# A change to a kernel

A Trainium2 kernel in Tile for eight cores. Each change is traced through the code before it is run; then its result is given, and at the end why.

## The inputs

From the reference program:

~~~python
kernel_name = 'mk_seq_postln_d1_jaxref_r4_12b041'
~~~

The reference program's inputs, by name, type and shape, before any split over the cores:

~~~text
L0_attn_x: bfloat16 [4, 1024, 512]
L0_attn_Wq: bfloat16 [512, 512]
L0_attn_Wk: bfloat16 [512, 32]
L0_attn_Wv: bfloat16 [512, 32]
L0_attn_Wo: bfloat16 [512, 512]
L0_attn_bo: bfloat16 [512]
L0_ffn_gate_w: bfloat16 [512, 1536]
L0_ffn_up_w: bfloat16 [512, 1536]
L0_ffn_down_w: bfloat16 [1536, 512]
L0_ffn_gate_scale: bfloat16 [1536]
L0_ffn_up_scale: bfloat16 [1536]
L0_ffn_down_scale: bfloat16 [512]
~~~

## The kernel

This version passes the check below.

~~~python
from contextlib import ExitStack
import numpy as np
import ml_dtypes
import concourse.bass as bass
import concourse.tile as tile
from concourse import mybir
BF = mybir.dt.bfloat16
F32 = mybir.dt.float32
U16 = mybir.dt.uint16
ALU = mybir.AluOpType
ACT = mybir.ActivationFunctionType
AX = mybir.AxisListType
BIG = -1.0e9
GROUPS = [list(range(8))]
def input_shard_spec():
    return {
        "L0_attn_x": (("core_a", "core_b"), None, None),
        "L0_ffn_gate_w": ("core_a", ("core_b", "hbm")),
        "L0_ffn_up_w": ("core_a", ("core_b", "hbm")),
        "L0_ffn_down_w": (("core_b", "hbm"), "core_a"),
        "L0_ffn_gate_scale": (("core_b", "hbm"),),
        "L0_ffn_up_scale": (("core_b", "hbm"),),
        "L0_ffn_down_scale": ("core_a",),
    }
def _bf(a):
    return np.ascontiguousarray(np.asarray(a, np.float32).astype(ml_dtypes.bfloat16))
def _tables():
    pos = np.arange(-128, 1024).astype(np.float32)
    inv = np.exp(-np.log(np.float32(10000.0)) * (np.arange(0, 16, 2).astype(np.float32) / 16))
    th = pos[None, :] * inv.astype(np.float32)[:, None]
    cos = np.ones((32, 1152), np.float32)
    sin = np.zeros((32, 1152), np.float32)
    cos[0:8] = np.cos(th)
    cos[8:16] = np.cos(th)
    sin[0:8] = -np.sin(th)
    sin[8:16] = np.sin(th)
    cs = np.stack([np.tile(cos, (4, 1)), np.tile(sin, (4, 1))], axis=1)
    swap = np.zeros((128, 128), np.float32)
    for p in range(128):
        d = p % 32
        q = p + 8 if d < 8 else (p - 8 if d < 16 else p)
        swap[q, p] = 1.0
    ident = np.eye(128, dtype=np.float32)
    r = np.arange(32)
    low = np.where(r[:, None] <= r[None, :], BIG, 0.0)
    high = np.where(r[:, None] > r[None, :], BIG, 0.0)
    strips = np.tile(np.concatenate([low.T, high.T], axis=1), (4, 1))
    win0 = np.zeros((2, 128, 4, 160), np.float32)
    for h in range(2):
        for t in range(4):
            w = np.zeros((32, 160), np.float32)
            w[:, 0:32] = low.T
            w[:, 128:160] = high.T
            if h == 0:
                w[:, : 128 - 32 * t] = BIG
            win0[h, :, t] = np.tile(w, (4, 1))
    eye32 = np.tile(np.eye(32, dtype=np.float32), (4, 1))
    blk = np.zeros((128, 4), np.float32)
    for t in range(4):
        blk[32 * t:32 * t + 32, t] = 1.0
    first = np.concatenate([ident, swap, blk, strips, eye32], axis=1)
    dyn = np.transpose(win0, (1, 0, 2, 3)).reshape(128, -1)
    return _bf(cs.reshape(128, -1)), _bf(first), _bf(dyn)
LATENCY = {"PE": 200, "ACT": 200, "DVE": 150, "POOL": 120, "EXT": 0, "DMA": 0}
ORDER = """
zp fi x0 xp0 wk wk4 xT0 x1 xp1 x2 xp2 xT1 w0 xT2 mag0 k0 cs0 rawk0 qa0 rpk0 cosk0 sink0 wq q0 wv k0T qs0 w1 mag1
v0 rawq0 dy rpq0 cosq0 va0 x3 x4 sinq0 xp3 vb0 bo xT3 q0T xp4 sc qm0 S2 xT4 qa1 cs1 S0 m2 w2 k256 sc2 m0 q1
rawk256 qs1 mag2 e0 rpk256 wo cosk256 sink256 qa2 e2 qm1 f0 S3 k256T v1 m3 rawq1 f2 gu va1 cosq1 rpq1 xb0 wgu e3
S1 sinq1 q2 q1T vb1 p0 m1 S6 rawq2 f3 m6 q3 e1 cosq2 p3 rpq2 p2 f1 pl0 qs2 S4 rawq3 p1 m4 pv00 rpq3 pv01 on00
qm2 e4 on01 ot00 e6 f4 ot01 dn S7 sinq3 xb1 y0 p4 m7 xb2 sinq2 e7 f6 S5 st0 wdn cosq3 p6 m5 f7 rs0 q3T e5 q2T
S12 xb3 p7 m12 x10 S8 pl1 f5 e12 xq0 m8 xt0 p5 S9 e8 pv10 m9 pv11 g0000 on10 g0001 e9 S11 on11 f8 g0010 m11 p8
g0011 f9 th00 S10 ot11 e11 f12 gg00 g0200 m10 g0201 g0210 uu00 p9 g0211 e10 g0500 h00 ot10 f11 g0501 p11 g0510
th02 g0511 pl2 uu02 f10 th05 S13 gg02 uu05 S15 gg05 p12 h02 g0300 p10 m13 y1 h05 e13 m15 pv20 st1 g0301 e15
g0310 g0311 g0400 on20 rs1 g0401 th03 g0410 ot20 uu03 pv21 gg03 x11 g0411 on21 S14 th04 g0100 h03 f13 uu04 gg04
xq1 g0101 h04 xt1 p13 g0110 g0111 m14 z00 th01 ot21 e14 g1000 gg01 y2 uu01 pl3 g1001 h01 g1010 st2 z01 z02 rs2
z03 z04 x12 z05 xq2 zs0 g1011 xt2 g1400 g1401 th10 g1410 uu10 zr0 g1411 gg10 f14 h10 th14 g2300 ob0 uu14 g2301
p14 g2310 gg14 g2311 out0 f15 h14 th23 bc0 g2000 p15 uu23 g2001 gg23 g2010 g2011 h23 g2500 th20 g2501 uu20 g2510
gg20 g2511 h20 pv30 th25 g2100 uu25 g2101 gg25 bw0 g2110 h25 g2111 on30 g2400 th21 g2401 ot30 uu21 so0 g2410
gg21 g2411 pv31 h21 th24 g2200 uu24 g2201 gg24 g2210 h24 g2211 on31 z20 th22 ot31 uu22 gg22 z21 h22 g1300 z22
z23 z24 z25 g1301 zs2 g1310 g1311 y3 th13 uu13 zr2 gg13 ob2 g1100 g1101 g1110 h13 out2 st3 z10 bc2 g1111 g1200
rs3 th11 g1201 uu11 g1210 gg11 g1211 x13 h11 g1500 z11 th12 xq3 uu12 gg12 g1501 bw2 xt3 g1510 h12 g1511 z12 th15
so2 uu15 z13 gg15 h15 z14 z15 g3100 zs1 g3101 g3110 g3111 g3500 th31 zr1 g3501 uu31 g3510 gg31 g3511 ob1 g3000
th35 g3001 uu35 g3010 gg35 out1 g3011 h35 g3400 bc1 h31 th30 g3401 uu30 g3410 gg30 g3411 h30 g3200 th34 g3201
uu34 g3210 gg34 g3211 h34 g3300 th32 g3301 uu32 g3310 gg32 bw1 g3311 h32 z30 th33 uu33 gg33 z31 so1 h33 z32 z33
z34 z35 zs3 zr3 ob3 out3 bc3 bw3 so3
"""
class Plan:
    def __init__(self, slots):
        self.ops, self.names, self.slots = [], {}, slots
    def add(self, name, eng, cost, deps, fn, prio, alloc=None, until=None, at=0, more=()):
        alloc = ([(alloc, until)] if alloc else []) + list(more)
        self.names[name] = len(self.ops)
        self.ops.append(dict(name=name, eng=eng, cost=cost, deps=deps, fn=fn, prio=prio, alloc=alloc, at=at))
    def order(self, slack=150):
        ops, idx = self.ops, self.names
        n = len(ops)
        deps = [[idx[d] for d in o["deps"]] for o in ops]
        users = [[] for _ in range(n)]
        for i, ds in enumerate(deps):
            for d in ds:
                users[d].append(i)
        left = [len(ds) for ds in deps]
        at = [o["at"] for o in ops]
        until = [[(tag, [idx[x] for x in us]) for tag, us in o["alloc"]] for o in ops]
        fin, start, free = [None] * n, [None] * n, {}
        held = {t: [] for t in self.slots}
        ready = {i for i in range(n) if left[i] == 0}
        for _ in range(n):
            first, cand = {}, []
            for i in sorted(ready):
                o = ops[i]
                t = max(at[i], free.get(o["eng"], 0))
                for tag, _ in until[i]:
                    ends, busy = [], 0
                    for us in held[tag]:
                        if any(fin[x] is None for x in us):
                            busy += 1
                        else:
                            ends.append(max(fin[x] + LATENCY[ops[x]["eng"]] for x in us))
                    k = self.slots[tag]
                    if busy >= k:
                        t = None
                        break
                    over = busy + len(ends) - k
                    if over >= 0:
                        t = max(t, sorted(ends)[over])
                if t is None:
                    continue
                cand.append((t, o["prio"], i))
                e = o["eng"]
                first[e] = min(first.get(e, t), t)
            if not cand:
                raise RuntimeError([ops[i]["name"] for i in ready])
            pick = None
            for e in ("PE", "ACT", "DVE", "POOL", "EXT", "DMA"):
                if e not in first:
                    continue
                t0 = first[e]
                c = min((x for x in cand if ops[x[2]]["eng"] == e and x[0] <= t0 + slack), key=lambda x: (x[1], x[0], x[2]))
                if pick is None or c[0] < pick[0]:
                    pick = c
            t, _, i = pick
            o = ops[i]
            start[i], fin[i] = t, t + o["cost"]
            if o["eng"] != "EXT":
                free[o["eng"]] = fin[i]
            for tag, us in until[i]:
                held[tag] = [h for h in held[tag] if any(fin[x] is None or fin[x] + 400 > t for x in h)] + [us]
            ready.remove(i)
            for u in users[i]:
                same = ops[u]["eng"] == o["eng"]
                at[u] = max(at[u], fin[i] + (60 if same else LATENCY[o["eng"]]))
                left[u] -= 1
                if left[u] == 0:
                    ready.add(u)
        return sorted(range(n), key=lambda i: (start[i], i)), start, fin
def kernel(tc, ins, outs):
    nc = tc.nc
    out = outs[0]
    x = ins["L0_attn_x"]
    cs_np, fi_np, dy_np = _tables()
    cs_d = nc.inline_tensor(cs_np, name="cs_tab")
    fi_d = nc.inline_tensor(fi_np, name="fi_tab")
    dy_d = nc.inline_tensor(dy_np, name="dy_tab")
    NDY = dy_np.shape[1] // 2
    pid = nc.sync.partition_id()
    half = pid % 2
    with (
        tc.sbuf_pool(name="const", bufs=1) as cp,
        tc.sbuf_pool(name="work", bufs=2) as wp,
        tc.sbuf_pool(name="small", bufs=3) as sp,
        tc.psum_pool(name="psS", bufs=2) as psS,
        tc.psum_pool(name="psA", bufs=2) as psA,
        tc.psum_pool(name="psF", bufs=2) as psF,
        ExitStack() as stack,
    ):
        nhalf = cp.tile([128, 1], F32, name="nhalf")
        nc.gpsimd.memset(nhalf[:], -0.5)
        warm = cp.tile([128, 1], F32, name="warm")
        nc.gpsimd.memset(warm[:], 1.0)
        warm2 = cp.tile([128, 1], F32, name="warm2")
        nc.gpsimd.tensor_tensor(warm2[:], warm[:], nhalf[:], op=ALU.pow)
        warm3 = cp.tile([128, 1], F32, name="warm3")
        nc.scalar.activation(warm3[:], warm[:], ACT.Exp)
        zero = cp.tile([128, 512], BF, name="zero")
        nc.vector.memset(zero[:], 0.0)
        zp = psA.tile([128, 512], F32, name="zp", tag="A")
        xs = cp.tile([128, 5, 512], BF, name="xs")
        x0 = x[0]
        fi = cp.tile([128, 356], BF, name="fi")
        wk = cp.tile([128, 4, 32], BF, name="wk")
        wq = cp.tile([128, 4, 512], BF, name="wq")
        cs = cp.tile([128, 2, 640], BF, name="cs")
        wraw = cp.tile([128, 2304], BF, name="wraw")
        scl = cp.tile([128, 1024], BF, name="scl")
        dy = cp.tile([128, NDY], BF, name="dy")
        wv = cp.tile([128, 4, 32], BF, name="wv")
        wo = cp.tile([128, 4, 512], BF, name="wo")
        bo = cp.tile([128, 512], BF, name="bo")
        cs_v = cs_d[:, :].rearrange("p (a t) -> p a t", a=2)
        nc.scalar.dma_start(out=fi[:], in_=fi_d[:, :])
        nc.scalar.dma_start(out=wk[:], in_=ins["L0_attn_Wk"].rearrange("(c p) o -> p c o", p=128))
        nc.scalar.dma_start(out=wraw[:, 0:768].rearrange("p (c i) -> p c i", c=2),
                            in_=ins["L0_ffn_gate_w"].rearrange("(c p) i -> p c i", p=128))
        nc.scalar.dma_start(out=wq[:], in_=ins["L0_attn_Wq"].rearrange("(c p) o -> p c o", p=128))
        nc.sync.dma_start(out=xs[:, 0, :], in_=x0[bass.ds(half * 384, 128), :])
        nc.sync.dma_start(
            out=xs[:, 1:3, :], in_=x0[bass.ds(half * 512, 256), :].rearrange("(n p) c -> p n c", p=128))
        nc.sync.dma_start(out=cs[:, :, 0:256], in_=cs_v[:, :, bass.ds(half * 512, 256)])
        nc.scalar.dma_start(out=wraw[:, 768:1536].rearrange("p (c i) -> p c i", c=2),
                            in_=ins["L0_ffn_up_w"].rearrange("(c p) i -> p c i", p=128))
        nc.sync.dma_start(out=wv[:], in_=ins["L0_attn_Wv"].rearrange("(c p) o -> p c o", p=128))
        nc.sync.dma_start(out=dy[:], in_=dy_d[:, bass.ds(half * NDY, NDY)])
        nc.sync.dma_start(
            out=xs[:, 3:5, :], in_=x0[bass.ds(half * 512 + 256, 256), :].rearrange("(n p) c -> p n c", p=128))
        nc.sync.dma_start(out=bo[:], in_=ins["L0_attn_bo"][:].partition_broadcast(128))
        nc.sync.dma_start(out=scl[:, 0:384], in_=ins["L0_ffn_gate_scale"][:].partition_broadcast(128))
        nc.sync.dma_start(out=scl[:, 384:768], in_=ins["L0_ffn_up_scale"][:].partition_broadcast(128))
        nc.sync.dma_start(out=cs[:, :, 256:640], in_=cs_v[:, :, bass.ds(half * 512 + 256, 384)])
        nc.sync.dma_start(out=wraw[:, 1536:2304].rearrange("p (c i) -> p c i", c=3),
                          in_=ins["L0_ffn_down_w"].rearrange("(c p) i -> p c i", p=128))
        nc.sync.dma_start(out=scl[:, 768:1024], in_=ins["L0_ffn_down_scale"][:].partition_broadcast(128))
        wo_v = ins["L0_attn_Wo"].rearrange("(g2 u h2 d) o -> h2 g2 d u o", g2=2, u=4, h2=2)
        for h2 in range(2):
            for g2 in range(2):
                j = 2 * h2 + g2
                nc.sync.dma_start(out=wo[32 * j:32 * j + 32], in_=wo_v[h2, g2])
        ident, swap, blkb = fi[:, 0:128], fi[:, 128:256], fi[:, 256:260]
        strips = fi[:, 260:324].rearrange("p (a k) -> p a k", a=2)
        eye32 = fi[:, 324:356]
        win0 = dy[:].rearrange("p (t k) -> p t k", t=4)
        blk = cp.tile([128, 4], F32, name="blk")
        nc.vector.tensor_copy(blk[:], blkb)
        every = cp.tile([128, 4, 8, 512], BF, name="every")
        wgu = cp.tile([128, 8, 1536], BF, name="wgu")
        wdn = cp.tile([128, 8, 768], BF, name="wdn")
        cc = stack.enter_context(tc.collective(replica_groups=GROUPS, shared_outs=[wgu[:], wdn[:], every[:]], sems=7))
        xT = cp.tile([128, 4, 640], BF, name="xT")
        T = {}
        def xpose(n):
            T["xp", n] = pt = psF.tile([128, 4, 128], BF, name="pt", tag="F")
            for c in range(4):
                nc.tensor.transpose(pt[:, c, :], xs[:, n, c * 128:(c + 1) * 128], ident)
        def xevac(n, eng):
            eng(xT[:, :, n * 128:(n + 1) * 128], T["xp", n][:])
        wk4 = cp.tile([128, 4, 4, 32], BF, name="wk4")
        kT = cp.tile([128, 640], BF, name="kT")
        qT = cp.tile([128, 4, 4, 128], BF, name="qT")
        va = cp.tile([128, 17, 33], BF, name="va")
        vb = cp.tile([128, 4, 4, 33], BF, name="vb")
        def kproj(a, n):
            T["k", a] = kp = psF.tile([128, 512], F32, name="kp", tag="F")
            for c in range(4):
                nc.tensor.matmul(kp[:, 0:n], lhsT=wk4[:, c].rearrange("p a b -> p (a b)"),
                                 rhs=xT[:, c, a:a + n], start=(c == 0), stop=(c == 3))
        def qproj(b):
            T["q", b] = qp = psF.tile([128, 512], F32, name="qp", tag="F")
            s = slice(128 + 128 * b, 256 + 128 * b)
            for g in range(4):
                for c in range(4):
                    nc.tensor.matmul(qp[:, 128 * g:128 * g + 128], lhsT=wq[:, c, g * 128:(g + 1) * 128], rhs=xT[:, c, s],
                                     start=(c == 0), stop=(c == 3), skip_group_check=True)
        def r_raw(key, n, scale):
            T[key, "raw"] = raw = sp.tile([128, n], BF, name=f"raw{n}")
            nc.scalar.activation(raw[:], T[key][:, 0:n], ACT.Copy, scale=scale)
        def r_swap(key, n):
            T[key, "rp"] = rp = psF.tile([128, 512], F32, name="rp", tag="F")
            nc.tensor.matmul(rp[:, 0:n], lhsT=swap, rhs=T[key, "raw"][:], start=True, stop=True)
        def r_view(key, a):
            return a if key[0] == "k" else a.rearrange("p (g t) -> p g t", g=4)
        def r_tab(key, k, n):
            if key[0] == "k":
                return cs[:, k, key[1]:key[1] + n]
            b = key[1]
            return cs[:, k, 128 + 128 * b:256 + 128 * b].unsqueeze(1).to_broadcast([128, 4, 128])
        def r_cos(key, n, eng):
            T[key, "t1"] = t1 = sp.tile([128, n], BF, name=f"t1{n}")
            eng.tensor_tensor(r_view(key, t1[:]), r_view(key, T[key, "raw"][:]), r_tab(key, 0, n), op=ALU.mult)
        def r_sin(key, n):
            T[key, "t2"] = t2 = sp.tile([128, n], BF, name=f"t2{n}")
            nc.vector.tensor_tensor(r_view(key, t2[:]), r_view(key, T[key, "rp"][:, 0:n]), r_tab(key, 1, n), op=ALU.mult)
        def r_add(key, n):
            dst = kT[:, key[1]:key[1] + n] if key[0] == "k" else qT[:, key[1]]
            nc.vector.tensor_tensor(dst, r_view(key, T[key, "t1"][:]), r_view(key, T[key, "t2"][:]), op=ALU.add)
        def vproj(k):
            T["v", k] = vp = psF.tile([128, 9, 32], F32, name="vp", tag="F")
            for w in range(9 * k, min(9 * k + 9, 17)):
                for c in range(4):
                    nc.tensor.matmul(vp[:, w - 9 * k, :], lhsT=xT[:, c, 32 * w:32 * w + 128], rhs=wv[:, c, :],
                                     start=(c == 0), stop=(c == 3), skip_group_check=True)
        def vevac(k):
            w1 = min(9 * k + 9, 17)
            nc.scalar.copy(va[:, 9 * k:w1, 0:32], T["v", k][:, 0:w1 - 9 * k, :])
        def vlow(k):
            for t in range(4):
                nc.gpsimd.tensor_scalar(vb[:, 2 * k:2 * k + 2, t, :], va[:, 8 * k:8 * k + 8:4, :], blk[:, t:t + 1], None,
                                        op0=ALU.mult)
        wsum = cp.tile([128, 2304], BF, name="wsum")
        wmag = cp.tile([128, 2304], BF, name="wmag")
        wmine = cp.tile([128, 2304], BF, name="wmine")
        def q_mag(k):
            s = slice(768 * k, 768 * k + 768)
            nc.vector.tensor_scalar(wmag[:, s].bitcast(U16), wraw[:, s].bitcast(U16), 0x7F80, None, op0=ALU.bitwise_and)
            nc.vector.tensor_scalar(wmag[:, s], wmag[:, s], 2.0 ** -6, 1.5 * 2.0 ** 4, op0=ALU.max, op1=ALU.mult)
        def q_add(k, eng):
            s = slice(768 * k, 768 * k + 768)
            eng.tensor_tensor(wsum[:, s], wraw[:, s], wmag[:, s], op=ALU.add)
        def q_sub(k, eng):
            s = slice(768 * k, 768 * k + 768)
            eng.tensor_tensor(wraw[:, s], wsum[:, s], wmag[:, s], op=ALU.subtract)
        def q_scale(k, eng):
            c = 3 if k == 2 else 2
            v = lambda t: t[:, 768 * k:768 * k + 768].rearrange("p (c i) -> p c i", c=c)
            sc = scl[:, 384 * k:384 * k + 768 // c]
            eng.tensor_tensor(v(wmine), v(wraw), sc.unsqueeze(1).to_broadcast([128, c, 768 // c]), op=ALU.mult)
        def send_weights(k):
            a, n, dst = ((0, 1536, wgu), (1536, 768, wdn))[k]
            i = cc.remote_dma_broadcast_einops(dst[:], wmine[:, a:a + n], remote_sem=cc.sems[k], repeat="R p f -> S p R f")
            cc.wait_inc(cc.sems[k], i, acquire=[dst[:]])
        xb = cp.tile([128, 4, 512], BF, name="xb")
        wgv = wgu[:].rearrange("p s (m c i) -> p s m c i", m=2, c=2)
        wdv = wdn[:].rearrange("p s (c i) -> p s c i", c=3)
        OT = cp.tile([128, 4, 4, 128], BF, name="OT")
        x1T = cp.tile([128, 4, 512], BF, name="x1T")
        x1 = cp.tile([128, 4, 512], BF, name="x1")
        hT = cp.tile([128, 12, 512], BF, name="hT")
        def a_scores(n):
            b, u = n // 4, n % 4
            gp, hp = u // 2, u % 2
            T["S", n] = S = psS.tile([128, 2, 512], F32, name="S", tag="S")
            Sv = S[:, :, 0:320].rearrange("p h (g k) -> p h g k", g=2)
            for g2 in range(2):
                for t in range(4):
                    w0 = 128 * b + 32 * t
                    for h2 in range(2):
                        h = 2 * hp + h2
                        H = slice(32 * h, 32 * h + 32)
                        nc.tensor.matmul(Sv[32 * t:32 * t + 32, h2, g2, :],
                                         lhsT=qT[H, b, gp + 2 * g2, 32 * t:32 * t + 32], rhs=kT[H, w0:w0 + 160],
                                         start=(g2 == 0), stop=False, tile_position=(32 * h, 32 * t),
                                         skip_group_check=True)
            for t in range(4):
                r = slice(32 * t, 32 * t + 32)
                for h2 in range(2):
                    h = 2 * hp + h2
                    H = slice(32 * h, 32 * h + 32)
                    if b == 0:
                        nc.tensor.matmul(Sv[r, h2], lhsT=eye32[H], rhs=win0[H, t].unsqueeze(1).to_broadcast([32, 2, 160]),
                                         start=False, stop=True, tile_position=(32 * h, 32 * t), skip_group_check=True)
                    else:
                        nc.tensor.matmul(
                            S[r, h2, 0:320].rearrange("p (g a k) -> p g a k", g=2, k=32)[:, :, 0:5:4, :],
                            lhsT=eye32[H], rhs=strips[H].unsqueeze(1).to_broadcast([32, 2, 2, 32]),
                            start=False, stop=True, tile_position=(32 * h, 32 * t), skip_group_check=True)
        def a_view(n):
            return T["S", n][:, :, 0:320].rearrange("p h (g k) -> p h g k", g=2)
        def a_max(n):
            T["nm", n] = nm = sp.tile([128, 4], F32, name="nm")
            nc.vector.tensor_reduce(nm[:].rearrange("p (h g) -> p h g", h=2), a_view(n), axis=AX.X, op=ALU.max,
                                    negate=True)
        def a_exp(n):
            if ("P", n // 4) not in T:
                T["P", n // 4] = wp.tile([128, 16, 160], BF, name="P")
            for j in range(4):
                nc.scalar.activation(T["P", n // 4][:, 4 * (n % 4) + j, :], a_view(n)[:, j // 2, j % 2, :], ACT.Exp,
                                     bias=T["nm", n][:, j:j + 1])
        def a_flip(n):
            T["f", n] = pt = psA.tile([128, 4, 128], BF, name="ptp", tag="A")
            for j in range(4):
                nc.tensor.transpose(pt[:, j, :], T["P", n // 4][:, 4 * (n % 4) + j, 32:160], ident)
        def a_evac(n, eng):
            if ("pm", n // 4) not in T:
                T["pm", n // 4] = wp.tile([128, 4, 4, 4, 32], BF, name="pm")
            eng(T["pm", n // 4][:, :, n % 4].rearrange("p t j q -> p j t q"),
                T["f", n][:].rearrange("p j (t q) -> p j t q", t=4))
        def a_low(b):
            T["pl", b] = pl = wp.tile([128, 16, 32], BF, name="pl")
            nc.vector.transpose(pl[:], T["P", b][:, :, 0:32])
        def a_pv(b, tp):
            T["ov", b, tp] = ov = psA.tile([128, 8, 33], F32, name="ov", tag="A")
            pm, pl = T["pm", b], T["pl", b]
            for t2 in range(2):
                t = 2 * tp + t2
                for g in range(4):
                    nc.tensor.matmul(ov[:, 4 * t2 + g, :], lhsT=pm[:, t, g].rearrange("p j q -> p (j q)"),
                                     rhs=va[:, 4 * b + t + 1, :], start=True, stop=False, skip_group_check=True)
                    nc.tensor.matmul(ov[:, 4 * t2 + g, :], lhsT=pl[:, 4 * g:4 * g + 4, :].rearrange("p h q -> p (h q)"),
                                     rhs=vb[:, b, t, :], start=False, stop=True, skip_group_check=True)
        def a_norm(b, tp):
            ov = T["ov", b, tp]
            rz = sp.tile([128, 8, 1], F32, name="rz")
            nc.vector.reciprocal(rz[:], ov[:, :, 32:33])
            T["on", b, tp] = on = sp.tile([128, 4, 2, 32], BF, name="on")
            nc.vector.tensor_tensor(on[:].rearrange("p g t d -> p t g d"),
                                    ov[:, :, 0:32].rearrange("p (t g) d -> p t g d", t=2),
                                    rz[:].rearrange("p (t g) o -> p t g o", t=2).to_broadcast([128, 2, 4, 32]),
                                    op=ALU.mult)
        def a_turn(b, tp):
            nc.vector.transpose(OT[:, b, :, 64 * tp:64 * tp + 64], T["on", b, tp][:].rearrange("p g t d -> p g (t d)"))
        def l_stat(key):
            stt = sp.tile([128, 6], F32, name="stt")
            nc.vector.bn_stats(stt[:], T[key][:])
            T[key, "mv"] = mv = sp.tile([128, 2], F32, name="mv")
            nc.vector.bn_aggr(mv[:], stt[:])
            T[key, "ve"] = ve = sp.tile([128, 1], F32, name="ve")
            nc.vector.tensor_scalar(ve[:], mv[:, 1:2], 1e-5, None, op0=ALU.add)
        def l_rstd(key, bias):
            mv, ve = T[key, "mv"], T[key, "ve"]
            T[key, "rs"] = rs = sp.tile([128, 1], F32, name="rs")
            nc.gpsimd.tensor_tensor(rs[:], ve[:], nhalf[:], op=ALU.pow)
            if bias:
                T[key, "nb"] = nb = sp.tile([128, 1], F32, name="nb")
                nc.gpsimd.tensor_scalar(nb[:], mv[:, 0:1], rs[:], -1.0, op0=ALU.mult, op1=ALU.mult)
        def o_proj(b):
            T["y", b] = yp = psA.tile([128, 512], F32, name="yp", tag="A")
            nc.tensor.matmul(yp[:], lhsT=ident, rhs=xb[:, b, :], start=True, stop=False)
            for g in range(4):
                nc.tensor.matmul(yp[:], lhsT=OT[:, b, g, :], rhs=wo[:, g, :], start=False, stop=(g == 3))
        def o_norm(b):
            k = ("y", b)
            nc.scalar.activation(x1[:, b, :], T[k][:], ACT.Identity, bias=T[k, "nb"][:], scale=T[k, "rs"][:])
        def o_pose(b):
            T["xt", b] = pt = psA.tile([128, 4, 128], BF, name="pt2", tag="A")
            for c in range(4):
                nc.tensor.transpose(pt[:, c, :], x1[:, b, c * 128:(c + 1) * 128], ident)
        def o_evac(b):
            nc.scalar.copy(x1T[:, :, b * 128:(b + 1) * 128], T["xt", b][:])
        def f_up(b, ip, m, i2):
            if (m, i2) == (0, 0):
                T["fp", b, ip] = psF.tile([128, 2, 2, 128], F32, name="fp", tag="F")
            fp = T["fp", b, ip]
            it = 2 * ip + i2
            for c in range(4):
                s = (c // 2) * 4 + it // 3
                i0 = (it % 3) * 128
                nc.tensor.matmul(fp[:, m, i2, :], lhsT=wgv[:, s, m, c % 2, i0:i0 + 128], rhs=x1T[:, c, 128 * b:128 * b + 128],
                                 start=(c == 0), stop=(c == 3), skip_group_check=True)
        def f_tanh(b, ip):
            T["th", b, ip] = th = sp.tile([128, 2, 128], F32, name="th")
            nc.scalar.activation(th[:], T["fp", b, ip][:, 0], ACT.Tanh, scale=0.5)
        def f_copy(b, ip):
            T["uu", b, ip] = uu = sp.tile([128, 2, 128], BF, name="uu")
            nc.scalar.activation(uu[:], T["fp", b, ip][:, 1], ACT.Copy, scale=0.5)
        def f_gate(b, ip):
            T["gg", b, ip] = gg = sp.tile([128, 2, 128], BF, name="gg")
            nc.vector.scalar_tensor_tensor(gg[:], T["th", b, ip][:], 1.0, T["fp", b, ip][:, 0], op0=ALU.add, op1=ALU.mult)
        def f_mul(b, ip):
            nc.vector.tensor_tensor(hT[:, 2 * ip:2 * ip + 2, 128 * b:128 * b + 128], T["gg", b, ip][:], T["uu", b, ip][:],
                                    op=ALU.mult)
        def f_down(b, k):
            if k == 0:
                T["z", b] = psA.tile([128, 512], F32, name="y2p", tag="A")
                nc.tensor.matmul(T["z", b][:], lhsT=ident, rhs=x1[:, b, :], start=True, stop=False)
            for it in range(2 * k, 2 * k + 2):
                nc.tensor.matmul(T["z", b][:].rearrange("p (a o) -> p a o", a=2), lhsT=hT[:, it, 128 * b:128 * b + 128],
                                 rhs=wdv[:, it // 3::4, it % 3, :], start=False, stop=(it == 11))
        def f_norm(b):
            k = ("z", b)
            T["ob", b] = ob = sp.tile([128, 512], BF, name="ob")
            nc.vector.tensor_scalar(ob[:], T[k][:], T[k, "mv"][:, 0:1], T[k, "rs"][:], op0=ALU.subtract, op1=ALU.mult)
        def f_send(b):
            rows = out[:, :, :].rearrange("n s f -> (n s) f").rearrange("(r b p) f -> b p r f", r=8, b=4)[b]
            parts = ((0, 128),) if b < 3 else ((0, 64), (64, 128))
            for k, (p0, p1) in enumerate(parts):
                sem = cc.sems[2 + b + k]
                i = cc.remote_dma_broadcast_einops(every[p0:p1, b], T["ob", b][p0:p1], remote_sem=sem, repeat="R p f -> S p R f")
                cc.wait_inc(sem, i, acquire=[every[p0:p1, b]])
            for p0, p1 in parts:
                nc.sync.dma_start(out=rows[p0:p1], in_=every[p0:p1, b])
        nc.gpsimd.memset(va[:, :, 32:33], 1.0)
        dve, act = nc.vector.tensor_copy, nc.scalar.copy
        plan = Plan({"S": 2, "A": 2, "F": 2, "P": 2, "pm": 2, "pl": 2, "raw": 3, "t": 3, "on": 3, "th": 3, "uu": 3, "gg": 3})
        add = plan.add
        for name, at in (("fi", 11050), ("x0", 12150), ("wk", 12500), ("x1", 13250), ("x2", 13250), ("w0", 13850),
                         ("cs0", 14250), ("wq", 15850), ("wv", 16050), ("w1", 16650), ("dy", 17150), ("x3", 17900),
                         ("x4", 17900), ("bo", 18300), ("sc", 18900), ("cs1", 19400), ("w2", 20000), ("sc2", 20200),
                         ("wo", 21800)):
            add(name, "EXT", 0, [], None, 0, at=at)
        def rope(key, n, prio, c):
            nm = f"{key[0]}{key[1]}"
            add("raw" + nm, "ACT", c[0], [nm], lambda: r_raw(key, n, 1.0 if key[0] == "k" else 32.0 ** -0.5), prio,
                more=[("raw", ["rp" + nm, "cos" + nm])])
            add("rp" + nm, "PE", c[1], ["raw" + nm], lambda: r_swap(key, n), prio, alloc="F", until=["sin" + nm])
            tab = ["cs0"] if key[1] == 0 else ["cs1"]
            late = nm in ("q2", "q3")
            add("cos" + nm, "POOL" if late else "DVE", 1150 if late else c[2], ["raw" + nm] + tab,
                lambda: r_cos(key, n, nc.gpsimd if late else nc.vector), prio, more=[("t", [nm + "T"])])
            add("sin" + nm, "DVE", c[3], ["rp" + nm] + tab, lambda: r_sin(key, n), prio)
            add(nm + "T", "DVE", c[2], ["cos" + nm, "sin" + nm], lambda: r_add(key, n), prio)
        add("zp", "PE", 2990, [], lambda: [nc.tensor.matmul(zp[:], lhsT=zero[:, 0:128], rhs=zero[:], start=True, stop=True)
                                           for _ in range(7)], 0, at=9200)
        for n in range(5):
            p = 1 if n < 2 else 12 + n
            add(f"xp{n}", "PE", 300, [f"x{n}", "fi"], lambda n=n: xpose(n), p, alloc="F", until=[f"xT{n}"])
            add(f"xT{n}", "DVE" if n == 1 else "ACT", 330 if n == 1 else 480, [f"xp{n}"],
                lambda n=n: xevac(n, dve if n == 1 else act), p)
        add("wk4", "DVE", 200, ["wk"], lambda: nc.vector.tensor_copy(wk4[:], wk[:].unsqueeze(2).to_broadcast([128, 4, 4, 32])), 0)
        add("k0", "PE", 450, ["wk4", "xT0", "xT1"], lambda: kproj(0, 256), 2, alloc="F", until=["rawk0"])
        rope(("k", 0), 256, 2, (270, 110, 200, 340))
        add("k256", "PE", 640, ["wk4", "xT2", "xT3", "xT4"], lambda: kproj(256, 384), 18, alloc="F", until=["rawk256"])
        rope(("k", 256), 384, 18, (370, 160, 270, 470))
        for b in range(4):
            p = 3 if b == 0 else 20 * b
            add(f"q{b}", "PE", 900, ["wq", f"xT{b + 1}"], lambda b=b: qproj(b), p, alloc="F", until=[f"rawq{b}"])
            rope(("q", b), 512, p, (480, 240, 340, 600))
        for k in range(2):
            p = (9, 38)[k]
            add(f"v{k}", "PE", 700, ["wv"] + [f"xT{j}" for j in range(5)][:3 + 2 * k], lambda k=k: vproj(k), p, alloc="F", until=[f"va{k}"])
            add(f"va{k}", "ACT", 290, [f"v{k}"], lambda k=k: vevac(k), p)
        for k in range(2):
            add(f"vb{k}", "POOL", 1200, ["va0"] if k == 0 else ["va0", "va1"], lambda k=k: vlow(k), 9 + 30 * k)
        for k in range(3):
            add(f"mag{k}", "DVE", 660, [f"w{k}"], lambda k=k: q_mag(k), 5)
            add(f"qa{k}", "POOL", 1600, [f"mag{k}"], lambda k=k: q_add(k, nc.gpsimd), 5)
            add(f"qs{k}", "POOL", 1600, [f"qa{k}"], lambda k=k: q_sub(k, nc.gpsimd), 5)
            add(f"qm{k}", "POOL" if k == 2 else "DVE", 1600 if k == 2 else 500, [f"qs{k}", "sc" if k < 2 else "sc2"],
                lambda k=k: q_scale(k, nc.gpsimd if k == 2 else nc.vector), 5)
        add("gu", "POOL", 300, ["qm0", "qm1"], lambda: send_weights(0), 4)
        add("dn", "POOL", 300, ["qm2"], lambda: send_weights(1), 4)
        add("wgu", "EXT", 9200, ["gu"], None, 0)
        add("wdn", "EXT", 4900, ["dn", "wgu"], None, 0)
        for b in range(4):
            o = 20 * b
            add(f"xb{b}", "POOL", 1100, [f"x{b + 1}", "bo", "gu" if b == 0 else "dn"],
                lambda b=b: nc.gpsimd.tensor_tensor(xb[:, b, :], xs[:, 1 + b, :], bo[:], op=ALU.add), 6 if b == 0 else o + 10)
            for u in range(4):
                n = 4 * b + u
                ks = ["k0T"] if b == 0 else ["k0T", "k256T"]
                add(f"S{n}", "PE", 420, [f"q{b}T", "dy"] + ks, lambda n=n: a_scores(n), o + 3, alloc="S", until=[f"e{n}"])
                add(f"m{n}", "DVE", 730, [f"S{n}"], lambda n=n: a_max(n), o + 3)
                first = [("P", [f"pl{b}"] + [f"f{4 * b + j}" for j in range(4)])]
                add(f"e{n}", "ACT", 1110, [f"m{n}"] + ([f"e{4 * b}"] if u else []), lambda n=n: a_exp(n), o + 3,
                    more=[] if u else first)
                add(f"f{n}", "PE", 270, [f"e{n}"], lambda n=n: a_flip(n), o + 2, alloc="A", until=[f"p{n}"])
                add(f"p{n}", "DVE" if u % 2 else "ACT", 340 if u % 2 else 480, [f"f{n}"] + ([f"p{4 * b}"] if u else []),
                    lambda n=n, u=u: a_evac(n, dve if u % 2 else act), o + 2,
                    more=[] if u else [("pm", [f"pv{b}0", f"pv{b}1"])])
            P4 = [f"p{4 * b + u}" for u in range(4)]
            add(f"pl{b}", "DVE", 600, [f"e{4 * b + u}" for u in range(4)], lambda b=b: a_low(b), o + 1,
                more=[("pl", [f"pv{b}0", f"pv{b}1"])])
            for tp in range(2):
                add(f"pv{b}{tp}", "PE", 330, P4 + [f"pl{b}", f"vb{b // 2}", "va0"] + (["va1"] if b > 1 else []),
                    lambda b=b, tp=tp: a_pv(b, tp), o + 1, alloc="A", until=[f"on{b}{tp}"])
                add(f"on{b}{tp}", "DVE", 590, [f"pv{b}{tp}"], lambda b=b, tp=tp: a_norm(b, tp), o + 1,
                    more=[("on", [f"ot{b}{tp}"])])
                add(f"ot{b}{tp}", "DVE", 340, [f"on{b}{tp}"], lambda b=b, tp=tp: a_turn(b, tp), o + 1)
            add(f"y{b}", "PE", 1320, [f"ot{b}0", f"ot{b}1", f"xb{b}", "wo"], lambda b=b: o_proj(b), o, alloc="A", until=[f"x1{b}"])
            add(f"st{b}", "DVE", 1000, [f"y{b}"], lambda b=b: l_stat(("y", b)), o)
            add(f"rs{b}", "POOL", 820, [f"st{b}"], lambda b=b: l_rstd(("y", b), True), o)
            add(f"x1{b}", "ACT", 660, [f"rs{b}"], lambda b=b: o_norm(b), o)
            add(f"xq{b}", "PE", 260, [f"x1{b}"], lambda b=b: o_pose(b), o, alloc="A", until=[f"xt{b}"])
            add(f"xt{b}", "ACT", 480, [f"xq{b}"], lambda b=b: o_evac(b), o)
            o += 100
            for ip in range(6):
                for m in range(2):
                    for i2 in range(2):
                        first = (m, i2) == (0, 0)
                        add(f"g{b}{ip}{m}{i2}", "PE", 265, [f"xt{b}", "wgu"] + ([] if first else [f"g{b}{ip}00"]),
                            lambda b=b, ip=ip, m=m, i2=i2: f_up(b, ip, m, i2), o + 2 - 0.1 * (not first),
                            alloc="F" if first else None, until=[f"gg{b}{ip}", f"uu{b}{ip}"] if first else None)
                add(f"th{b}{ip}", "ACT", 265, [f"g{b}{ip}{k}" for k in ("00", "01", "10", "11")], lambda b=b, ip=ip: f_tanh(b, ip), o + 1,
                    more=[("th", [f"gg{b}{ip}"])])
                add(f"uu{b}{ip}", "ACT", 265, [f"th{b}{ip}"], lambda b=b, ip=ip: f_copy(b, ip), o + 1,
                    more=[("uu", [f"h{b}{ip}"])])
                add(f"gg{b}{ip}", "DVE", 340, [f"th{b}{ip}"], lambda b=b, ip=ip: f_gate(b, ip), o + 1,
                    more=[("gg", [f"h{b}{ip}"])])
                add(f"h{b}{ip}", "DVE", 200, [f"gg{b}{ip}", f"uu{b}{ip}"], lambda b=b, ip=ip: f_mul(b, ip), o + 1)
            for k in range(6):
                add(f"z{b}{k}", "PE", 530 + (265 if k == 0 else 0), [f"h{b}{k}", "wdn"] + ([f"z{b}{k - 1}"] if k else [f"h{b}4"]),
                    lambda b=b, k=k: f_down(b, k), o, alloc=None if k else "A", until=None if k else [f"ob{b}"])
            add(f"zs{b}", "DVE", 1000, [f"z{b}5"], lambda b=b: l_stat(("z", b)), 0)
            add(f"zr{b}", "POOL", 530, [f"zs{b}"], lambda b=b: l_rstd(("z", b), False), 0)
            add(f"ob{b}", "DVE", 720, [f"zr{b}"], lambda b=b: f_norm(b), 0)
            add(f"out{b}", "POOL", 300, [f"ob{b}"], lambda b=b: f_send(b), 0)
            add(f"bc{b}", "DMA", 2950, [f"out{b}"], None, 0)
            add(f"bw{b}", "EXT", 1300, [f"bc{b}"], None, 0)
            add(f"so{b}", "DMA", 3150, [f"bw{b}"], None, 0)
        order = [plan.names[name] for name in ORDER.split()]
        with tc.manual_schedule(engines={mybir.EngineType.Pool, mybir.EngineType.PE, mybir.EngineType.DVE, mybir.EngineType.Activation}):
            for i in order:
                if plan.ops[i]["fn"] is not None:
                    plan.ops[i]["fn"]()
~~~

## The check

Each version is built for the chip and then run in the instruction-level simulator with its race detector on. The run must end, and the outputs must be finite and agree with the reference within bounds. A version can fail by a data race, a semaphore race, a deadlock, NaN or inf, wrong values, a read of memory that it has not written, or a refusal by the build. The simulator fills memory that was never written with NaN and refuses most reads of bytes that still belong to an earlier tile. Tile gives a tile its slot at its first write; tiles of one tag take their slots in the order in which the code first writes them, while other ready work may be reordered; a deadlock over slots is found when the kernel is built.

## Change 1, to the kernel above

~~~diff
--- before.py
+++ after.py
@@ -62,28 +62,6 @@
     dyn = np.transpose(win0, (1, 0, 2, 3)).reshape(128, -1)
     return _bf(cs.reshape(128, -1)), _bf(first), _bf(dyn)
 LATENCY = {"PE": 200, "ACT": 200, "DVE": 150, "POOL": 120, "EXT": 0, "DMA": 0}
-ORDER = """
-zp fi x0 xp0 wk wk4 xT0 x1 xp1 x2 xp2 xT1 w0 xT2 mag0 k0 cs0 rawk0 qa0 rpk0 cosk0 sink0 wq q0 wv k0T qs0 w1 mag1
-v0 rawq0 dy rpq0 cosq0 va0 x3 x4 sinq0 xp3 vb0 bo xT3 q0T xp4 sc qm0 S2 xT4 qa1 cs1 S0 m2 w2 k256 sc2 m0 q1
-rawk256 qs1 mag2 e0 rpk256 wo cosk256 sink256 qa2 e2 qm1 f0 S3 k256T v1 m3 rawq1 f2 gu va1 cosq1 rpq1 xb0 wgu e3
-S1 sinq1 q2 q1T vb1 p0 m1 S6 rawq2 f3 m6 q3 e1 cosq2 p3 rpq2 p2 f1 pl0 qs2 S4 rawq3 p1 m4 pv00 rpq3 pv01 on00
-qm2 e4 on01 ot00 e6 f4 ot01 dn S7 sinq3 xb1 y0 p4 m7 xb2 sinq2 e7 f6 S5 st0 wdn cosq3 p6 m5 f7 rs0 q3T e5 q2T
-S12 xb3 p7 m12 x10 S8 pl1 f5 e12 xq0 m8 xt0 p5 S9 e8 pv10 m9 pv11 g0000 on10 g0001 e9 S11 on11 f8 g0010 m11 p8
-g0011 f9 th00 S10 ot11 e11 f12 gg00 g0200 m10 g0201 g0210 uu00 p9 g0211 e10 g0500 h00 ot10 f11 g0501 p11 g0510
-th02 g0511 pl2 uu02 f10 th05 S13 gg02 uu05 S15 gg05 p12 h02 g0300 p10 m13 y1 h05 e13 m15 pv20 st1 g0301 e15
-g0310 g0311 g0400 on20 rs1 g0401 th03 g0410 ot20 uu03 pv21 gg03 x11 g0411 on21 S14 th04 g0100 h03 f13 uu04 gg04
-xq1 g0101 h04 xt1 p13 g0110 g0111 m14 z00 th01 ot21 e14 g1000 gg01 y2 uu01 pl3 g1001 h01 g1010 st2 z01 z02 rs2
-z03 z04 x12 z05 xq2 zs0 g1011 xt2 g1400 g1401 th10 g1410 uu10 zr0 g1411 gg10 f14 h10 th14 g2300 ob0 uu14 g2301
-p14 g2310 gg14 g2311 out0 f15 h14 th23 bc0 g2000 p15 uu23 g2001 gg23 g2010 g2011 h23 g2500 th20 g2501 uu20 g2510
-gg20 g2511 h20 pv30 th25 g2100 uu25 g2101 gg25 bw0 g2110 h25 g2111 on30 g2400 th21 g2401 ot30 uu21 so0 g2410
-gg21 g2411 pv31 h21 th24 g2200 uu24 g2201 gg24 g2210 h24 g2211 on31 z20 th22 ot31 uu22 gg22 z21 h22 g1300 z22
-z23 z24 z25 g1301 zs2 g1310 g1311 y3 th13 uu13 zr2 gg13 ob2 g1100 g1101 g1110 h13 out2 st3 z10 bc2 g1111 g1200
-rs3 th11 g1201 uu11 g1210 gg11 g1211 x13 h11 g1500 z11 th12 xq3 uu12 gg12 g1501 bw2 xt3 g1510 h12 g1511 z12 th15
-so2 uu15 z13 gg15 h15 z14 z15 g3100 zs1 g3101 g3110 g3111 g3500 th31 zr1 g3501 uu31 g3510 gg31 g3511 ob1 g3000
-th35 g3001 uu35 g3010 gg35 out1 g3011 h35 g3400 bc1 h31 th30 g3401 uu30 g3410 gg30 g3411 h30 g3200 th34 g3201
-uu34 g3210 gg34 g3211 h34 g3300 th32 g3301 uu32 g3310 gg32 bw1 g3311 h32 z30 th33 uu33 gg33 z31 so1 h33 z32 z33
-z34 z35 zs3 zr3 ob3 out3 bc3 bw3 so3
-"""
 class Plan:
     def __init__(self, slots):
         self.ops, self.names, self.slots = [], {}, slots
@@ -231,10 +209,11 @@
         win0 = dy[:].rearrange("p (t k) -> p t k", t=4)
         blk = cp.tile([128, 4], F32, name="blk")
         nc.vector.tensor_copy(blk[:], blkb)
-        every = cp.tile([128, 4, 8, 512], BF, name="every")
+        every = cp.tile([128, 3, 8, 512], BF, name="every")
+        every3 = cp.tile([128, 2, 8, 256], BF, name="every3")
         wgu = cp.tile([128, 8, 1536], BF, name="wgu")
         wdn = cp.tile([128, 8, 768], BF, name="wdn")
-        cc = stack.enter_context(tc.collective(replica_groups=GROUPS, shared_outs=[wgu[:], wdn[:], every[:]], sems=7))
+        cc = stack.enter_context(tc.collective(replica_groups=GROUPS, shared_outs=[wgu[:], wdn[:], every[:], every3[:]], sems=8))
         xT = cp.tile([128, 4, 640], BF, name="xT")
         T = {}
         def xpose(n):
@@ -425,28 +404,34 @@
                 nc.tensor.transpose(pt[:, c, :], x1[:, b, c * 128:(c + 1) * 128], ident)
         def o_evac(b):
             nc.scalar.copy(x1T[:, :, b * 128:(b + 1) * 128], T["xt", b][:])
+        def f_tok(b):
+            return (128 * b, 128) if b < 3 else (384 + 64 * (b - 3), 64)
         def f_up(b, ip, m, i2):
+            t0, w = f_tok(b)
+            n = 256 // w
             if (m, i2) == (0, 0):
-                T["fp", b, ip] = psF.tile([128, 2, 2, 128], F32, name="fp", tag="F")
+                T["fp", b, ip] = psF.tile([128, 2, n, w], F32, name="fp", tag="F")
             fp = T["fp", b, ip]
-            it = 2 * ip + i2
-            for c in range(4):
-                s = (c // 2) * 4 + it // 3
-                i0 = (it % 3) * 128
-                nc.tensor.matmul(fp[:, m, i2, :], lhsT=wgv[:, s, m, c % 2, i0:i0 + 128], rhs=x1T[:, c, 128 * b:128 * b + 128],
-                                 start=(c == 0), stop=(c == 3), skip_group_check=True)
+            for i in range(n // 2 * i2, n // 2 * (i2 + 1)):
+                it = n * ip + i
+                for c in range(4):
+                    s = (c // 2) * 4 + it // 3
+                    i0 = (it % 3) * 128
+                    nc.tensor.matmul(fp[:, m, i, :], lhsT=wgv[:, s, m, c % 2, i0:i0 + 128], rhs=x1T[:, c, t0:t0 + w],
+                                     start=(c == 0), stop=(c == 3), skip_group_check=True)
         def f_tanh(b, ip):
-            T["th", b, ip] = th = sp.tile([128, 2, 128], F32, name="th")
-            nc.scalar.activation(th[:], T["fp", b, ip][:, 0], ACT.Tanh, scale=0.5)
+            T["th", b, ip] = th = sp.tile([128, 256], F32, name="th").rearrange("p (i t) -> p i t", t=f_tok(b)[1])
+            nc.scalar.activation(th, T["fp", b, ip][:, 0], ACT.Tanh, scale=0.5)
         def f_copy(b, ip):
-            T["uu", b, ip] = uu = sp.tile([128, 2, 128], BF, name="uu")
-            nc.scalar.activation(uu[:], T["fp", b, ip][:, 1], ACT.Copy, scale=0.5)
+            T["uu", b, ip] = uu = sp.tile([128, 256], BF, name="uu").rearrange("p (i t) -> p i t", t=f_tok(b)[1])
+            nc.scalar.activation(uu, T["fp", b, ip][:, 1], ACT.Copy, scale=0.5)
         def f_gate(b, ip):
-            T["gg", b, ip] = gg = sp.tile([128, 2, 128], BF, name="gg")
-            nc.vector.scalar_tensor_tensor(gg[:], T["th", b, ip][:], 1.0, T["fp", b, ip][:, 0], op0=ALU.add, op1=ALU.mult)
+            T["gg", b, ip] = gg = sp.tile([128, 256], BF, name="gg").rearrange("p (i t) -> p i t", t=f_tok(b)[1])
+            nc.vector.scalar_tensor_tensor(gg, T["th", b, ip], 1.0, T["fp", b, ip][:, 0], op0=ALU.add, op1=ALU.mult)
         def f_mul(b, ip):
-            nc.vector.tensor_tensor(hT[:, 2 * ip:2 * ip + 2, 128 * b:128 * b + 128], T["gg", b, ip][:], T["uu", b, ip][:],
-                                    op=ALU.mult)
+            t0, w = f_tok(b)
+            n = 256 // w
+            nc.vector.tensor_tensor(hT[:, n * ip:n * ip + n, t0:t0 + w], T["gg", b, ip], T["uu", b, ip], op=ALU.mult)
         def f_down(b, k):
             if k == 0:
                 T["z", b] = psA.tile([128, 512], F32, name="y2p", tag="A")
@@ -454,19 +439,64 @@
             for it in range(2 * k, 2 * k + 2):
                 nc.tensor.matmul(T["z", b][:].rearrange("p (a o) -> p a o", a=2), lhsT=hT[:, it, 128 * b:128 * b + 128],
                                  rhs=wdv[:, it // 3::4, it % 3, :], start=False, stop=(it == 11))
+        def f_down2(b, i0, i1):
+            t0, w = f_tok(b)
+            if i0 == 0:
+                T["z", b] = psA.tile([128, 256], F32, name="y2p", tag="A")
+            for it in range(i0 - (i0 == 0), i1):
+                for ch in range(2):
+                    if it < 0:
+                        lhsT, rhs = ident[:, t0 - 384:t0 - 320], x1[:, 3, 256 * ch:256 * ch + 256]
+                    else:
+                        lhsT, rhs = hT[:, it, t0:t0 + 64], wdv[:, it // 3 + 4 * ch, it % 3, :]
+                    nc.tensor.matmul(T["z", b][64 * ch:64 * ch + 64, :], lhsT=lhsT, rhs=rhs, start=(it < 0), stop=(it == 11),
+                                     tile_position=(0, 64 * ch), skip_group_check=True)
+        pair = cp.tile([128, 2, 128], F32, name="pair")
+        ze = cp.tile([128, 2], F32, name="ze")
+        def f_pair():
+            i0, i1 = ident[:, 0:64], ident[:, 64:128]
+            for k, (p, q, op) in enumerate(((i0, i1, ALU.add), (i0, i1, ALU.add), (i0, i1, ALU.subtract), (i1, i0, ALU.subtract))):
+                nc.gpsimd.tensor_tensor(pair[:, k // 2, 64 * (k % 2):64 * (k % 2) + 64], p, q, op=op)
+            nc.gpsimd.tensor_scalar(pair[:], pair[:], 0.5, None, op0=ALU.mult)
+            nc.gpsimd.memset(ze[:, 0:1], 0.0)
+            nc.gpsimd.memset(ze[:, 1:2], 1e-5)
+        def f_half(b):
+            stt = sp.tile([128, 6], F32, name="stt")
+            nc.vector.bn_stats(stt[:], T["z", b][:])
+            T["mh", b] = mv = sp.tile([128, 2], F32, name="mv")
+            nc.vector.bn_aggr(mv[:], stt[:])
+        def f_join(b):
+            T["mo", b] = mo = psA.tile([128, 4], F32, name="mo", tag="A")
+            mv = T["mh", b]
+            nc.tensor.matmul(mo[:, 0:2], lhsT=pair[:, 0], rhs=ze[:], start=True, stop=False, skip_group_check=True)
+            nc.tensor.matmul(mo[:, 2:3], lhsT=pair[:, 1], rhs=mv[:, 0:1], start=True, stop=True, skip_group_check=True)
+            nc.tensor.matmul(mo[:, 0:2], lhsT=pair[:, 0], rhs=mv[:], start=False, stop=True, skip_group_check=True)
+        def f_var(b):
+            mo = T["mo", b]
+            mv = sp.tile([128, 4], F32, name="mv4")
+            nc.vector.tensor_copy(mv[:], mo[:])
+            T[("z", b), "mv"] = mv
+            T[("z", b), "ve"] = ve = sp.tile([128, 1], F32, name="ve")
+            nc.vector.scalar_tensor_tensor(ve[:], mv[:, 2:3], mv[:, 2:3], mv[:, 1:2], op0=ALU.mult, op1=ALU.add)
+        def f_send2(b):
+            a = b - 3
+            rows = out[:, :, :].rearrange("n s f -> (n s) f").rearrange("(r b p) f -> b p r f", r=8, b=4)[3]
+            rows = rows[64 * a:64 * a + 64]
+            for k, (p0, p1) in enumerate((((0, 128),), ((0, 64), (64, 128)))[a]):
+                sem = cc.sems[5 + a + k]
+                i = cc.remote_dma_broadcast_einops(every3[p0:p1, a], T["ob", b][p0:p1], remote_sem=sem, repeat="R p f -> S p R f")
+                cc.wait_inc(sem, i, acquire=[every3[p0:p1, a]])
+            for ch in range(2):
+                nc.sync.dma_start(out=rows[:, :, 256 * ch:256 * ch + 256], in_=every3[64 * ch:64 * ch + 64, a])
         def f_norm(b):
             k = ("z", b)
-            T["ob", b] = ob = sp.tile([128, 512], BF, name="ob")
+            T["ob", b] = ob = sp.tile([128, 512 if b < 3 else 256], BF, name="ob" if b < 3 else "ob2")
             nc.vector.tensor_scalar(ob[:], T[k][:], T[k, "mv"][:, 0:1], T[k, "rs"][:], op0=ALU.subtract, op1=ALU.mult)
         def f_send(b):
             rows = out[:, :, :].rearrange("n s f -> (n s) f").rearrange("(r b p) f -> b p r f", r=8, b=4)[b]
-            parts = ((0, 128),) if b < 3 else ((0, 64), (64, 128))
-            for k, (p0, p1) in enumerate(parts):
-                sem = cc.sems[2 + b + k]
-                i = cc.remote_dma_broadcast_einops(every[p0:p1, b], T["ob", b][p0:p1], remote_sem=sem, repeat="R p f -> S p R f")
-                cc.wait_inc(sem, i, acquire=[every[p0:p1, b]])
-            for p0, p1 in parts:
-                nc.sync.dma_start(out=rows[p0:p1], in_=every[p0:p1, b])
+            i = cc.remote_dma_broadcast_einops(every[:, b], T["ob", b][:], remote_sem=cc.sems[2 + b], repeat="R p f -> S p R f")
+            cc.wait_inc(cc.sems[2 + b], i, acquire=[every[:, b]])
+            nc.sync.dma_start(out=rows, in_=every[:, b])
         nc.gpsimd.memset(va[:, :, 32:33], 1.0)
         dve, act = nc.vector.tensor_copy, nc.scalar.copy
         plan = Plan({"S": 2, "A": 2, "F": 2, "P": 2, "pm": 2, "pl": 2, "raw": 3, "t": 3, "on": 3, "th": 3, "uu": 3, "gg": 3})
@@ -550,12 +580,14 @@
             add(f"x1{b}", "ACT", 660, [f"rs{b}"], lambda b=b: o_norm(b), o)
             add(f"xq{b}", "PE", 260, [f"x1{b}"], lambda b=b: o_pose(b), o, alloc="A", until=[f"xt{b}"])
             add(f"xt{b}", "ACT", 480, [f"xq{b}"], lambda b=b: o_evac(b), o)
-            o += 100
-            for ip in range(6):
+        for b in range(5):
+            o = 20 * b + 100
+            x1d = f"xt{min(b, 3)}"
+            for ip in range(6 if b < 3 else 3):
                 for m in range(2):
                     for i2 in range(2):
                         first = (m, i2) == (0, 0)
-                        add(f"g{b}{ip}{m}{i2}", "PE", 265, [f"xt{b}", "wgu"] + ([] if first else [f"g{b}{ip}00"]),
+                        add(f"g{b}{ip}{m}{i2}", "PE", 265, [x1d, "wgu"] + ([] if first else [f"g{b}{ip}00"]),
                             lambda b=b, ip=ip, m=m, i2=i2: f_up(b, ip, m, i2), o + 2 - 0.1 * (not first),
                             alloc="F" if first else None, until=[f"gg{b}{ip}", f"uu{b}{ip}"] if first else None)
                 add(f"th{b}{ip}", "ACT", 265, [f"g{b}{ip}{k}" for k in ("00", "01", "10", "11")], lambda b=b, ip=ip: f_tanh(b, ip), o + 1,
@@ -565,17 +597,28 @@
                 add(f"gg{b}{ip}", "DVE", 340, [f"th{b}{ip}"], lambda b=b, ip=ip: f_gate(b, ip), o + 1,
                     more=[("gg", [f"h{b}{ip}"])])
                 add(f"h{b}{ip}", "DVE", 200, [f"gg{b}{ip}", f"uu{b}{ip}"], lambda b=b, ip=ip: f_mul(b, ip), o + 1)
-            for k in range(6):
-                add(f"z{b}{k}", "PE", 530 + (265 if k == 0 else 0), [f"h{b}{k}", "wdn"] + ([f"z{b}{k - 1}"] if k else [f"h{b}4"]),
-                    lambda b=b, k=k: f_down(b, k), o, alloc=None if k else "A", until=None if k else [f"ob{b}"])
-            add(f"zs{b}", "DVE", 1000, [f"z{b}5"], lambda b=b: l_stat(("z", b)), 0)
+            if b < 3:
+                for k in range(6):
+                    add(f"z{b}{k}", "PE", 530 + (265 if k == 0 else 0), [f"h{b}{k}", "wdn"] + ([f"z{b}{k - 1}"] if k else [f"h{b}4"]),
+                        lambda b=b, k=k: f_down(b, k), o, alloc=None if k else "A", until=None if k else [f"ob{b}"])
+                add(f"zs{b}", "DVE", 1000, [f"z{b}5"], lambda b=b: l_stat(("z", b)), 0)
+            else:
+                n = 12 if b == 3 else 8
+                add(f"z{b}0", "PE", 135 * n + 330, [f"h{b}{k}" for k in range(n // 4)] + ["wdn"], lambda b=b, n=n: f_down2(b, 0, n),
+                    o, alloc="A", until=[f"ob{b}"])
+                if n < 12:
+                    add(f"z{b}1", "PE", 740, [f"z{b}0", f"h{b}2"], lambda b=b, n=n: f_down2(b, n, 12), o)
+                add(f"zh{b}", "DVE", 600, [f"z{b}{int(n < 12)}"], lambda b=b: f_half(b), 0)
+                add(f"zj{b}", "PE", 400, [f"zh{b}", "pair"], lambda b=b: f_join(b), 0, alloc="A", until=[f"zs{b}"])
+                add(f"zs{b}", "DVE", 270, [f"zj{b}"], lambda b=b: f_var(b), 0)
             add(f"zr{b}", "POOL", 530, [f"zs{b}"], lambda b=b: l_rstd(("z", b), False), 0)
-            add(f"ob{b}", "DVE", 720, [f"zr{b}"], lambda b=b: f_norm(b), 0)
-            add(f"out{b}", "POOL", 300, [f"ob{b}"], lambda b=b: f_send(b), 0)
-            add(f"bc{b}", "DMA", 2950, [f"out{b}"], None, 0)
+            add(f"ob{b}", "DVE", 720 if b < 3 else 400, [f"zr{b}"], lambda b=b: f_norm(b), 0)
+            add(f"out{b}", "POOL", 300, [f"ob{b}"], lambda b=b: f_send(b) if b < 3 else f_send2(b), 0)
+            add(f"bc{b}", "DMA", 2950 if b < 3 else 1500, [f"out{b}"], None, 0)
             add(f"bw{b}", "EXT", 1300, [f"bc{b}"], None, 0)
-            add(f"so{b}", "DMA", 3150, [f"bw{b}"], None, 0)
-        order = [plan.names[name] for name in ORDER.split()]
+            add(f"so{b}", "DMA", 3150 if b < 3 else 1600, [f"bw{b}"], None, 0)
+        add("pair", "POOL", 1500, ["fi", "dn"], f_pair, 30)
+        order, start, fin = plan.order()
         with tc.manual_schedule(engines={mybir.EngineType.Pool, mybir.EngineType.PE, mybir.EngineType.DVE, mybir.EngineType.Activation}):
             for i in order:
                 if plan.ops[i]["fn"] is not None:
~~~

### Trace

1. The diff, hunk by hunk.
 - `ORDER` is removed; `order, start, fin = plan.order()` replaces it at the end.
 - `every` shrinks to `[128, 3, 8, 512]`; `every3` `[128, 2, 8, 256]` is new; `sems=7` becomes 8.
 - `f_tok` splits block 3 into two 64-token halves, b = 3 and 4; `f_up`, `f_tanh`, `f_copy`, `f_gate`, `f_mul` take width `w` and `n = 256 // w`.
 - `f_down2` writes a `[128, 256]` PSUM tile of tag "A" with `tile_position=(0, 64 * ch)`.
 - `pair`, `ze`, `f_pair`, `f_half`, `f_join`, `f_var` are new; `mo` is a `[128, 4]` F32 PSUM tile of tag "A".
 - `f_send2` sends `every3` on semaphores 5, 6, 7; `f_norm` uses tag "ob2" for halves; `f_send` loses its split.
 - The plan runs the feed-forward part for five b, with new ops `zh`, `zj`, `zs`, `pair`.

2. Space. `every` lost 8·512·2 = 8192 bytes per partition and `every3` takes 2·8·256·2 = 8192, so the two cancel. `pair` adds 1024 bytes, `ze` 8, and the "ob2" slots 3·512. Growth is small.

3. Feed-forward indices. For b = 0, `w = 128`, `n = 2`, one `it` per i2: `it = 2*ip + i2`, as before. For b = 3, `w = 64`, `n = 4`: i2 = 0 covers i = 0, 1 and i2 = 1 covers 2, 3; ip = 0..2 gives `it` 0..11. The `fp` tile is 2·4·64·4 = 2048 bytes, one bank. Each (m, i) group finishes its four c before another group's `start`, so a cleared bit costs nothing. `f_mul` writes hT rows 4ip..4ip+3, tokens 384..447 for b = 3 and 448..511 for b = 4. The 256-column th, uu and gg tiles viewed by `rearrange` have the shape of `fp[:, 0]` in both cases. The indices close.

4. `f_down2`. For b = 3, `n = 12`: `it` runs from -1 to 11. At -1 the operands are `ident[:, 0:64]` and `x1[:, 3, ...]`; for b = 4, `ident[:, 64:128]`. Then `wdv[:, it // 3 + 4 * ch, it % 3, :]` selects s = 0..3 for ch = 0 and 4..7 for ch = 1, the two halves that `it // 3::4` selected. Could the second ch's `start` spoil the first? Output partitions are 0-63 and 64-127. The Trainium skill's PSUM page says `first_mm` clears the bank only in the quadrants written, so the two halves are independent, and they are column tiles with the same rows, which may share a bank. b = 4 splits at 8: `z41` covers `it` 8..11 after h42, hT rows 8..11. That closes.

5. Sending. Semaphores: gu 0, dn 1, b = 0..2 take 2, 3, 4; a = 0 takes 5; a = 1 takes 6 and 7. Eight in all, each used once. `rows[64a:64a+64, :, 256ch:...]` is [64, 8, 256], as is `every3[64ch:64ch+64, a]`; a wait on the whole range is acquired before both stores. No shared wait arises.

6. `plan.order()`: can it raise for tag "A", with two slots? z3 holds one until ob3, and ob3 needs zj3, which needs the second. If z40 took the second slot before zj3, no candidate would remain. Run it by its costs: with g32's last piece at 0, PE does g40 to at least 1060, one piece of g41 to 1325. th32 ends near 465, gg32 near 1005, h32 near 1265, so z30 may start near 1415, within the slack of 150 and with priority 160 below 182. Thus z30 goes with g41 unfinished. It lasts 135·12 + 330 = 1950; then zh3 (200 + 600) and 150 make zj3 ready about 950 later. PE first needs 795 for the rest of g41, and h41 comes about 1000 or more after that. zj3 with priority 0 therefore precedes z40 on this estimate. The estimate assumes the other engines are idle enough at that point, so some doubt stays, but nothing shows a cycle.

7. `f_pair`. i0 and i1 are [128, 64] BF slices on GpSimd, outputs F32 in SBUF, scaled by 0.5: legal. Column m of `pair[:, 0]` has 0.5 at rows m and m+64 (both halves), so the product averages the two half rows; `pair[:, 1]` gives ± half their difference. Mean, and variance as mean of variances plus the squared half difference, are correct. "pair" runs after "fi", and zj depends on it.

8. `f_join` flags. First: `mo[:, 0:2]`, `start=True`, product with `ze`, giving (0, 1e-5). Second: `mo[:, 2:3]`, `start=True`, which clears the bits of the whole bank in all four quadrants, columns 0 and 1 included. Third: `mo[:, 0:2]`, `start=False`, finds its bits clear and overwrites. Is the 1e-5 lost? By the PSUM page, yes: a second `first_mm` makes the first group's next matmul overwrite. Size of the damage: z is a normalised x1 of variance about 1 plus the feed-forward output, so a missing 1e-5 changes the result by about 5e-6 relative, far under bfloat16 rounding. This is a fault in the code that a comparison would hardly see.

9. `f_var`. The reading line is `nc.vector.tensor_copy(mv[:], mo[:])`, over a `mo` of `[128, 4]`. Which columns of `mo` have been written? First matmul: 0 and 1. Second: 2. Third: 0 and 1 again. Column 3, bytes 12..15 of each partition, is written by no instruction. The Trainium skill states that `first_mm` clears bits, not data, and that bytes the matmul does not write keep their old data, so the `start=True` does not fill it.

10. What lies there? The slot of tag "A" has been through `zp`, ptp, ov, yp, pt2 and y2p tiles; many fill the first 16 bytes. So column 3 holds bytes of an earlier tile, and `mo` never takes them over by a write. The copy reads all four columns on every partition, for b = 3 and again for b = 4, whatever the schedule. That mv column 3 is never used afterwards (`mv[:, 0:1]`, `1:2`, `2:3` are) does not matter: the read itself is what the simulator refuses.

11. Weighing. Sending, indices and space hold up. The lost epsilon stays finite and within bounds. The slot cycle in `order()` is only a possibility and the estimate goes against it. The read of `mo` column 3 is certain on any order and comes in the first `f_var`, before any output of block 3 could be compared. The forecast is a refused read of bytes that still belong to an earlier tile.

Verdict before the run: it reads memory that it has not written, or goes out of bounds (chance of passing: 9 in 100).

### Result

The version read memory that it had not written, or went out of bounds.

~~~text
concourse.bass_interp.WorkerFailure: Worker process crashed during simulation: 1 (exit code 1), 2 (exit code 1), 3 (exit code 1), 4 (exit code 1), 5 (exit code 1), 6 (exit code 1), 7 (exit code 1), 8 (exit code 1)
Worker 1 raised RuntimeError: Attempt to read data for psum tensor mo_2070 (id: 96) accessed memory that's potentially conflicting with
- y2p_1831 (line 437, id: 90)
(The other workers' errors are in this exception's `raised`, and on stderr.)
~~~

## Trying a fix

Steps 9 and 10 found it: `mo_2070` is the `[128, 4]` tile whose column 3 nothing writes; `y2p_1831` owns those bytes. The copy must take columns 0:3. Step 8's lost 1e-5 is mended too: the column-2 start must precede the group on 0:2.

~~~diff
--- before.py
+++ after.py
@@ -469,11 +469,11 @@
             T["mo", b] = mo = psA.tile([128, 4], F32, name="mo", tag="A")
             mv = T["mh", b]
+            nc.tensor.matmul(mo[:, 2:3], lhsT=pair[:, 1], rhs=mv[:, 0:1], start=True, stop=True, skip_group_check=True)
             nc.tensor.matmul(mo[:, 0:2], lhsT=pair[:, 0], rhs=ze[:], start=True, stop=False, skip_group_check=True)
-            nc.tensor.matmul(mo[:, 2:3], lhsT=pair[:, 1], rhs=mv[:, 0:1], start=True, stop=True, skip_group_check=True)
             nc.tensor.matmul(mo[:, 0:2], lhsT=pair[:, 0], rhs=mv[:], start=False, stop=True, skip_group_check=True)
         def f_var(b):
             mo = T["mo", b]
             mv = sp.tile([128, 4], F32, name="mv4")
-            nc.vector.tensor_copy(mv[:], mo[:])
+            nc.vector.tensor_copy(mv[:, 0:3], mo[:, 0:3])
             T[("z", b), "mv"] = mv
             T[("z", b), "ve"] = ve = sp.tile([128, 1], F32, name="ve")
~~~

The copy now reads only columns that the three matmuls write, on all 128 partitions, and column 3 of `mv` has no reader. In the new order the second start clears bits but leaves column 2's data, and the third matmul adds to the epsilon. Tile sizes and the plan stay the same. What remains is a fault hidden behind the first read, most likely in `f_send2`, whose shapes and semaphore counts do agree on paper. Chance of passing: 87 in 100.

The patched version passed the check.

The pass confirms that copying columns 0:3 removes the refused read at its source; nothing is given up. The reorder was not tested alone and is not proven by it (neither was run on a chip). The cause's "the column-2 start must precede the group" is too strong: `start=False` on the `mo[:, 2:3]` matmul would also keep the term. For the read, a three-column `mo` and `mv` would do.

## Why change 1 failed

The deciding rule is the check's own: most reads of bytes that still belong to an earlier tile are refused, and this `tensor_copy` is such a read. Nothing protected these lines before the change: `mo` and its copy are new with it, and the earlier statistics read `T[key][:]` of tiles whose matmuls fill every column.

Only the checker objects: `f_var` and `f_norm` use only columns 0 to 2 of `mv`, `l_rstd` without its bias uses none, and the stale column goes nowhere. A chip would copy an old value and ignore it (not run).

The trace in hindsight. Steps 9 and 10 decided it, and the message confirms them, down to an earlier `y2p` in the slot.

Step 1 is wrong to list `zs` among the new ops: the kernel had it already, running `l_stat`, and the change only gives it `f_var` for the two halves. Nothing rests on this.

Step 5 is inexact in "a wait on the whole range": that holds for a = 0, while a = 1 announces two waits, one for each half of the partitions. Each store reads exactly one of those halves, so it still waits for its own count.

Step 6 is false in "one piece of g41 to 1325". Tag "F" has two slots; `g41` needs the one that `g32` holds until gg32 ends at 1005, plus 150. That piece therefore starts no earlier than 1155 and ends no earlier than 1420. The conclusion stands: since simulation began, `plan.order()` did not raise.

Step 8's lost 1e-5 follows from the PSUM page. The failing version stopped at the read, and the patched version starts column 2 first. By the step's estimate the check's bounds would tolerate the loss.

To carry over. When a change adds a tile that several instructions fill in parts, compare the bytes written, partition by partition and column by column, with the bytes that each reader covers, used afterwards or not. In PSUM, `start=True` writes only the matmul's own output and fills nothing else in the bank.
